# Deeper scan-output ring, shared scratch buffers, and a retuned background schedule in the fused AdaLN / selective-scan / MoE kernel

A Trainium2 kernel in raw Bass, reviewed for correctness before it was run.

## The reference

~~~python
import numpy as np
import jax
import jax.numpy as jnp
def _softmax(x, axis=-1):
    return jax.nn.softmax(x, axis=axis)
def _gelu(x):
    return jax.nn.gelu(x, approximate=True)
def _silu(x):
    return jax.nn.silu(x)
def _sigmoid(x):
    return jax.nn.sigmoid(x)
def _layernorm(x, axis=-1, eps=1e-05):
    m = jnp.mean(x, axis=axis, keepdims=True)
    v = jnp.var(x, axis=axis, keepdims=True)
    return (x - m) / jnp.sqrt(v + eps)
def _scatter_add(tgt, idx, src, axis=0):
    return tgt.at[idx].add(src)
def _segment_sum(src, seg, n):
    return jax.ops.segment_sum(src, seg, n)
kernel_name = 'mk_adaln_d1_jaxref_r4_9f0040'
def setup_inputs(seed: int=0):
    np.random.seed(seed)
    _w = jnp.asarray
    def _L0_attn_setup():
        import jax, jax.numpy as jnp
        import numpy as np
        D_INNER = 256
        STATE = 16
        DT_RANK = 64
        def _combine(carry, nxt):
            a1, b1 = carry
            a2, b2 = nxt
            return (a1 * a2, a2 * b1 + b2)
        key = jax.random.key(seed)
        k_u, k_x, k_dt, k_b = jax.random.split(key, 4)
        u = jax.random.normal(k_u, (2, 512, D_INNER), dtype=jnp.float32)
        A_log = jnp.broadcast_to(jnp.log(jnp.arange(1, STATE + 1, dtype=jnp.float32))[None, :], (D_INNER, STATE))
        W_x = jax.random.normal(k_x, (DT_RANK + 2 * STATE, D_INNER), dtype=jnp.float32) * 0.02
        W_dt = jax.random.normal(k_dt, (D_INNER, DT_RANK), dtype=jnp.float32) * 0.02
        dt_init = jnp.exp(jax.random.uniform(k_b, (D_INNER,), dtype=jnp.float32) * (np.log(0.1) - np.log(0.001)) + np.log(0.001))
        b_dt = dt_init + jnp.log(-jnp.expm1(-dt_init))
        D_param = jnp.ones((D_INNER,), dtype=jnp.float32)
        return {'u': u, 'A_log': A_log, 'W_x': W_x, 'W_dt': W_dt, 'b_dt': b_dt, 'D_param': D_param}
    _L0_attn_in = _L0_attn_setup()
    def _L0_ffn_setup():
        import jax, jax.numpy as jnp
        import numpy as np
        TOP_K = 2
        key = jax.random.key(seed)
        k1, k2, k3 = jax.random.split(key, 3)
        B, S, H, E = (4, 512, 256, 8)
        hidden_states = jax.random.normal(k1, (B, S, H), dtype=jnp.float32)
        Wg = jax.random.normal(k2, (H, E), dtype=jnp.float32) * H ** (-0.5)
        We = jax.random.normal(k3, (E, H, H), dtype=jnp.float32) * H ** (-0.5)
        be = jnp.zeros((E, H), dtype=jnp.float32)
        return {'hidden_states': hidden_states, 'Wg': Wg, 'We': We, 'be': be}
    _L0_ffn_in = _L0_ffn_setup()
    _L0_c = _w((lambda *s: np.random.randn(*s).astype(np.float32) * 0.05)(8, 256))
    _L0_wmod = _w((lambda *s: np.random.randn(*s).astype(np.float32) * 0.05)(256, 6 * 256) * 256 ** (-0.5))
    _d = {'L0_attn_u': _L0_attn_in['u'], 'L0_attn_A_log': _L0_attn_in['A_log'], 'L0_attn_W_x': _L0_attn_in['W_x'], 'L0_attn_W_dt': _L0_attn_in['W_dt'], 'L0_attn_b_dt': _L0_attn_in['b_dt'], 'L0_attn_D_param': _L0_attn_in['D_param'], 'L0_ffn_Wg': _L0_ffn_in['Wg'], 'L0_ffn_We': _L0_ffn_in['We'], 'L0_ffn_be': _L0_ffn_in['be'], 'L0_c': _L0_c, 'L0_wmod': _L0_wmod}
    _x0 = _d['L0_attn_u']
    _d['L0_attn_u'] = jax.random.normal(jax.random.fold_in(jax.random.key(seed), 1), (8, 1024, 256), dtype=_x0.dtype)
    del _x0
    return _d
def reference(L0_attn_u, L0_attn_A_log, L0_attn_W_x, L0_attn_W_dt, L0_attn_b_dt, L0_attn_D_param, L0_ffn_Wg, L0_ffn_We, L0_ffn_be, L0_c, L0_wmod):
    def _L0_attn_ref(u, A_log, W_x, W_dt, b_dt, D_param):
        import jax, jax.numpy as jnp
        import numpy as np
        D_INNER = 256
        STATE = 16
        DT_RANK = 64
        def _combine(carry, nxt):
            a1, b1 = carry
            a2, b2 = nxt
            return (a1 * a2, a2 * b1 + b2)
        N = A_log.shape[1]
        dt_rank = W_dt.shape[1]
        x_dbl = jnp.einsum('bld,ed->ble', u, W_x)
        dt_raw = x_dbl[..., :dt_rank]
        B_sel = x_dbl[..., dt_rank:dt_rank + N]
        C_sel = x_dbl[..., dt_rank + N:]
        dt = jax.nn.softplus(jnp.einsum('blr,dr->bld', dt_raw, W_dt) + b_dt)
        A = -jnp.exp(A_log)
        A_bar = jnp.exp(dt[..., None] * A)
        dB_u = (dt * u)[..., None] * B_sel[:, :, None, :]
        _, h = jax.lax.associative_scan(_combine, (A_bar, dB_u), axis=1)
        y = jnp.einsum('bldn,bln->bld', h, C_sel)
        return y + u * D_param
    def _L0_ffn_ref(hidden_states, Wg, We, be):
        import jax, jax.numpy as jnp
        import numpy as np
        TOP_K = 2
        B, S, H = hidden_states.shape
        T = B * S
        x = hidden_states.reshape(T, H)
        probs = jax.nn.softmax(x @ Wg, axis=-1)
        top_vals, top_idx = jax.lax.top_k(probs, TOP_K)
        gates = top_vals / jnp.sum(top_vals, axis=-1, keepdims=True)
        expert_out = jnp.einsum('th,ehd->etd', x, We) + be[:, None, :]
        tok = jnp.arange(T)[:, None]
        sel = expert_out[top_idx, tok, :]
        out = jnp.sum(gates[..., None] * sel, axis=1)
        return out.reshape(B, S, H)
    x = L0_attn_u
    mod = (_silu(L0_c) @ L0_wmod).reshape(L0_c.shape[0], 6, 1, -1)
    sa, ca, ga, sb, cb, gb = (mod[:, 0], mod[:, 1], mod[:, 2], mod[:, 3], mod[:, 4], mod[:, 5])
    ga = (2 * (ga >= 0) - 1) * jnp.maximum(jnp.abs(ga), 0.25)
    gb = (2 * (gb >= 0) - 1) * jnp.maximum(jnp.abs(gb), 0.25)
    h = _layernorm(x, axis=-1) * (1 + ca) + sa
    x = x + ga * _L0_attn_ref(h, L0_attn_A_log, L0_attn_W_x, L0_attn_W_dt, L0_attn_b_dt, L0_attn_D_param)
    h = _layernorm(x, axis=-1) * (1 + cb) + sb
    x = x + gb * _L0_ffn_ref(h, L0_ffn_Wg, L0_ffn_We, L0_ffn_be)
    return x
_drawn_inputs = setup_inputs
def setup_inputs(seed=0):
    import zlib
    import numpy as np
    out = dict(_drawn_inputs(seed))
    spreads = {'L0_attn_D_param': (1.0, 0.2), 'L0_ffn_be': (0.0, 0.448)}
    factors = {'L0_attn_A_log': 8.0, 'L0_attn_W_x': 5.976, 'L0_attn_W_dt': 8.0, 'L0_attn_b_dt': 7.774}
    for name, (base, spread) in spreads.items():
        noise = np.random.default_rng([zlib.crc32(name.encode()), seed]).standard_normal(out[name].shape)
        drawn = base * np.exp(spread * noise) if base else spread * noise
        out[name] = jnp.asarray(drawn.astype(out[name].dtype))
    for name, factor in factors.items():
        out[name] = (out[name] * factor).astype(out[name].dtype)
    return out
~~~

## The kernel before

This version passed the check below.

~~~python
from contextlib import ExitStack
import concourse.bass as bass
from concourse import mybir
ALU = mybir.AluOpType
ACT = mybir.ActivationFunctionType
AX = mybir.AxisListType
F32 = mybir.dt.float32
F32R = mybir.dt.float32r
NB, L, D, N, R, E = 8, 1024, 256, 16, 64, 8
P, BLK, CH = 128, 8, 512
EPS = 1e-5
SEM_MAX = 1500
class Queue:
    def __init__(self, ctx, nc, name):
        self.ctx, self.nc, self.name = ctx, nc, name
        self.items, self.n, self.k, self.sem = [], SEM_MAX, 0, None
    def do(self, fn, *after):
        if self.n >= SEM_MAX:
            self.sem = self.ctx.enter_context(self.nc.semaphore(f"{self.name}{self.k}"))
            self.k, self.n = self.k + 1, 0
        self.n += 1
        self.items.append((fn, after, self.sem, 1))
        return (self.sem, self.n)
    def dma(self, dst, src, sem, count, *after):
        self.items.append((lambda e: e.dma_start(dst, src), after, sem, 16))
        return (sem, 16 * count)
    def issue(self, eng):
        seen = {}
        for fn, after, sem, by in self.items:
            for s, v in after:
                if seen.get(id(s), 0) < v:
                    eng.wait_ge(s, v)
                    seen[id(s)] = v
            if fn is not None:
                fn(eng).then_inc(sem, by)
def adaln_block(nc, x, A_log, WxT, WdtT, b_dt, D_par, Wg, We, be, cT, wmod, out):
    with ExitStack() as ctx:
        def sb(name, shape, dt=F32):
            return ctx.enter_context(nc.sbuf_tensor(name, shape, dt))
        def sem(name):
            return ctx.enter_context(nc.semaphore(name))
        pe, act, dve, pool, sp = (Queue(ctx, nc, q) for q in ("pe", "act", "dve", "pool", "sp"))
        ps = ctx.enter_context(nc.psum_tensor("ps", [P, 8, CH], F32))
        BR, Y, MB = (0, 1, 2), (3, 4), (5, 6, 7)
        X = sb("X", [P, 3, BLK, D])
        xh = sb("xh", [P, BLK, D])
        hT = sb("hT", [P, 2, 2, L])
        h2T = sb("h2T", [P, 2, L])
        dt = sb("dt", [P, 2, L])
        dtu = sb("dtu", [P, 2, L])
        rows = sb("rows", [R + E, L])
        dtr, gT = rows[0:R], rows[R:R + E]
        S = sb("S", [P, 2, L], F32R)
        Cr = sb("Cr", [P, N, L])
        av = sb("av", [P, 3, CH])
        h = sb("h", [P, 4, L])
        sp_t = sb("sp_t", [P, 3, CH])
        identf = sb("identf", [P, P])
        selE = sb("selE", [P, 2 * N])
        sel = sb("sel", [P, 2 * N], F32R)
        wx = sb("wx", [P, 2, P])
        wrow = sb("wrow", [R + E, D])
        wdt, beb = wrow[0:R], wrow[R:R + E]
        we = sb("we", [P, 2, E, D])
        wg = sb("wg", [P, 2, E])
        wm = Cr[:, 0:3].rearrange("p n l -> p (n l)").rearrange("p (k m) -> p k m", k=2)
        cc = sb("cc", [P, 4, 2, NB])
        An = sb("An", [P, 3, 2, N])
        bd = sb("bd", [P, 2])
        Dp = sb("Dp", [P, 2])
        md = sb("md", [P, 6, 2, NB])
        mt = sb("mt", [P, 2, 2, NB])
        Dga = sb("Dga", [P, 2, NB])
        gbw = sb("gbw", [NB, 3, D])
        gbr = sb("gbr", [P, D])
        dga = sb("dga", [P, 2, 2, P])
        st = sb("st", [P, 2, BLK, 6])
        mv = sb("mv", [P, 2, BLK, 2])
        rs = sb("rs", [P, 2, 3, BLK])
        mhalf = sb("mhalf", [P, BLK])
        ga_t = sb("ga_t", [P, 7, BLK, E])
        gs = sb("gs", [P, 10, BLK])
        iw = sb("iw", [P, BLK, E])
        acc = sb("acc", [P, 2, D])
        s_x = [sem(f"s_x{i}") for i in range(3)]
        s_o = [sem(f"s_o{i}") for i in range(3)]
        s_w = sem("s_w")
        nw = 0
        def loadw(dst, src):
            nonlocal nw
            nw += 1
            return sp.dma(dst, src, s_w, nw)
        def load_x(b, *after):
            return sp.dma(X[:, b % 3], x[b].rearrange("(k p) d -> p k d", p=P), s_x[b % 3], b // 3 + 1, *after)
        ev_x = {0: load_x(0)}
        loadw(cc[:, 0], cT.rearrange("(k p) b -> p k b", p=P))
        loadw(wm, wmod.rearrange("(k p) m -> p k m", p=P))
        loadw(An[:, 0], A_log.rearrange("(k p) n -> p k n", p=P))
        loadw(bd[:], b_dt)
        loadw(Dp[:], D_par)
        wxv = WxT.rearrange("(k p) e -> p k e", p=P)
        loadw(wx[:, :, 0:96], wxv)
        loadw(wx[:, :, 96:128], wxv[:, :, 64:96])
        loadw(wdt, WdtT)
        loadw(wg[:], Wg.rearrange("(k p) e -> p k e", p=P))
        loadw(beb, be)
        loadw(we[:, 0], We[:, 0:P].rearrange("e p d -> p e d"))
        ev_w = loadw(we[:, 1], We[:, P:2 * P].rearrange("e p d -> p e d"))
        ev_x[1] = load_x(1)
        e = pool.do(lambda g: g.memset(identf[:], 0.0))
        ev_id = pool.do(lambda g: g.affine_select(out=identf[:], in_=identf[:], compare_op=ALU.not_equal, fill=1.0,
                                                  base=0, pattern=[[-1, P]], channel_multiplier=1), e)
        e = pool.do(lambda g: g.memset(selE[:], 0.0))
        for off in (64, 96):
            e = pool.do(lambda g, off=off: g.affine_select(out=selE[:], in_=selE[:], compare_op=ALU.not_equal,
                                                           fill=1.0, base=-off, pattern=[[-1, 2 * N]],
                                                           channel_multiplier=1), e)
        ev_sel = act.do(lambda g: g.activation(sel[:], selE[:], ACT.Copy), e)
        pool.do(lambda g: g.memset(mhalf[:], -0.5))
        for k in range(E):
            ev_c = pool.do(lambda g, k=k: g.memset(iw[:, :, k:k + 1], float(E - k)))
        e = act.do(lambda g: g.activation(An[:, 1], An[:, 0], ACT.Exp), ev_w)
        ev_A = dve.do(lambda g: g.tensor_scalar(An[:, 2], An[:, 1], -1.0, None, ALU.mult), e)
        e = act.do(lambda g: g.activation(cc[:, 1], cc[:, 0], ACT.Exp, scale=-1.0), ev_w)
        e = dve.do(lambda g: g.tensor_scalar(cc[:, 2], cc[:, 1], 1.0, None, ALU.add), e)
        e = dve.do(lambda g: g.reciprocal(cc[:, 3], cc[:, 2]), e)
        e = dve.do(lambda g: g.tensor_tensor(cc[:, 1], cc[:, 0], cc[:, 3], ALU.mult), e)
        for m in range(12):
            for k in range(2):
                ev = pe.do(lambda g, m=m, k=k: g.matmul(ps[:, MB[0], m * NB:(m + 1) * NB], wm[:, k, m * P:(m + 1) * P],
                                                        cc[:, 1, k, :], start=(k == 0), stop=(k == 1)), ev_w, e)
        ev_cs = e
        mdf = md[:].rearrange("p j h b -> p (j h b)")
        e = dve.do(lambda g: g.tensor_copy(mdf, ps[:, MB[0], 0:96]), ev)
        m_free = [e, e, e]
        for j in (1, 4):
            e = dve.do(lambda g, j=j: g.tensor_scalar(md[:, j], md[:, j], 1.0, None, ALU.add), e)
        e = dve.do(lambda g: g.scalar_tensor_tensor(out=mt[:, 0], in0=md[:, 2], scalar=-1.0, in1=md[:, 2],
                                                    op0=ALU.mult, op1=ALU.max), e)
        e = dve.do(lambda g: g.tensor_scalar(mt[:, 1], mt[:, 0], 0.25, None, ALU.max), e)
        e = dve.do(lambda g: g.tensor_scalar(mt[:, 0], md[:, 2], 0.0, 2.0, ALU.is_ge, ALU.mult), e)
        e = dve.do(lambda g: g.scalar_tensor_tensor(out=md[:, 2], in0=mt[:, 0], scalar=-1.0, in1=mt[:, 1],
                                                    op0=ALU.add, op1=ALU.mult), e)
        ev_md = dve.do(lambda g: g.tensor_tensor(Dga[:], md[:, 2], Dp[:].unsqueeze(2).to_broadcast([P, 2, NB]),
                                                 ALU.mult), e)
        for k in range(2):
            ev_wm = e = pe.do(lambda g, k=k: g.matmul(ps[0:NB, MB[1], 0:D], cc[:, 1, k, :], wm[:, k, 5 * D:6 * D],
                                                      start=(k == 0), stop=(k == 1)), ev_cs)
        m_free[1] = e = dve.do(lambda g: g.tensor_copy(gbw[:, 2], ps[0:NB, MB[1], 0:D]), e)
        e = dve.do(lambda g: g.scalar_tensor_tensor(out=gbw[:, 0], in0=gbw[:, 2], scalar=-1.0, in1=gbw[:, 2],
                                                    op0=ALU.mult, op1=ALU.max), e)
        e = dve.do(lambda g: g.tensor_scalar(gbw[:, 1], gbw[:, 0], 0.25, None, ALU.max), e)
        e = dve.do(lambda g: g.tensor_scalar(gbw[:, 0], gbw[:, 2], 0.0, 2.0, ALU.is_ge, ALU.mult), e)
        ev_gb = dve.do(lambda g: g.scalar_tensor_tensor(out=gbw[:, 2], in0=gbw[:, 0], scalar=-1.0, in1=gbw[:, 1],
                                                        op0=ALU.add, op1=ALU.mult), e)
        m_next = 0
        def take_m():
            nonlocal m_next
            while m_free[m_next] is None:
                m_next = (m_next + 1) % 3
            s = m_next
            m_next = (m_next + 1) % 3
            fr = m_free[s]
            m_free[s] = None
            return s, MB[s], fr
        def get_m():
            while sum(f is not None for f in m_free) < 2:
                yield 1
            return take_m()
        held, now, UB = set(), 0, 2 * N * 2
        tails, stage = set(), {"tail": "head"}
        def hold(what):
            while what in held:
                yield 1
            held.add(what)
        ev_hT, ev_S, ev_dt, ev_dtu, ev_dga = {}, {}, {}, {}, {}
        free_S, free_dt, free_xh = {}, {}, None
        def norm(src_ready, which, b, src, dst, dst_free):
            nonlocal free_xh
            w = which
            for k in range(BLK):
                dve.do(lambda g, k=k: g.bn_stats(st[:, w, k], src[:, k]), src_ready[k])
                yield
            for k in range(BLK):
                e = dve.do(lambda g, k=k: g.bn_aggr(mv[:, w, k], st[:, w, k]), (dve.sem, dve.n))
            e = dve.do(lambda g: g.tensor_scalar(rs[:, w, 0], mv[:, w, :, 1], EPS, None, ALU.add), e)
            e = pool.do(lambda g: g.tensor_tensor(rs[:, w, 1], rs[:, w, 0], mhalf[:], ALU.pow), e, ev_c)
            yield 4
            e = dve.do(lambda g: g.scalar_tensor_tensor(out=rs[:, w, 2], in0=mv[:, w, :, 0], scalar=-1.0,
                                                        in1=rs[:, w, 1], op0=ALU.mult, op1=ALU.mult), e)
            yield from hold("xh")
            first = free_xh
            ex = []
            for k in range(BLK):
                ex.append(act.do(lambda g, k=k: g.activation(xh[:, k], src[:, k], ACT.Identity,
                                                             bias=rs[:, w, 2, k:k + 1], scale=rs[:, w, 1, k:k + 1]),
                                 e, *([first] if first else [])))
                yield
            evs = {}
            while which == 0 and b >= 2 and b - 2 not in free_hT:
                yield 1
            if which == 0 and b >= 2:
                dst_free = [free_hT[b - 2]]
            for c in range(2):
                for hf in range(2):
                    s, bank, fr = yield from get_m()
                    for q in range(4):
                        k = 4 * c + q
                        e = pe.do(lambda g, k=k, q=q, hf=hf, bank=bank: g.transpose(
                            ps[:, bank, q * P:(q + 1) * P], xh[:, k, hf * P:(hf + 1) * P], identf[:]), ex[k], fr, ev_id)
                    free_xh = e
                    yield 1
                    evs[hf, c] = m_free[s] = act.do(
                        lambda g, hf=hf, c=c, bank=bank: g.activation(
                            dst[:, hf, c * CH:(c + 1) * CH], ps[:, bank], ACT.Identity,
                            bias=md[:, 3 * w, hf, b:b + 1], scale=md[:, 3 * w + 1, hf, b:b + 1]),
                        e, ev_md, *dst_free)
                    yield
            held.discard("xh")
            yield 1
            return evs
        free_hT, free_dga, free_spt = {}, {}, None
        free_dtr, ev_dtr = {}, {}
        def prologue(b):
            w = b % 2
            if b >= 2:
                while b >= 3 and b - 3 not in tails:
                    yield 1
                ev_x[b] = load_x(b, *([out_done[b - 3]] if b >= 3 else []))
                yield 5
            xs = X[:, b % 3]
            evs = yield from norm([ev_x[b]] * BLK, 0, b, xs, hT[:, w], [])
            ev_hT[b] = evs
            ev_dga[b] = {}
            for hf in range(2):
                ev_dga[b][hf] = dve.do(lambda g, hf=hf: g.tensor_scalar(dga[:, w, hf], identf[:], md[:, 2, hf, b:b + 1],
                                                                        None, ALU.mult), ev_id, ev_md,
                                       *([free_dga[b - 2]] if b >= 2 else []))
            ev_S[b], ev_dtr[b] = {}, {}
            for c in range(2):
                cs = slice(c * CH, (c + 1) * CH)
                s, bank, fr = yield from get_m()
                for k in range(2):
                    e = pe.do(lambda g, k=k, cs=cs, bank=bank: g.matmul(ps[:, bank], wx[:, k], hT[:, w, k, cs],
                                                                        start=(k == 0), stop=(k == 1)),
                              evs[k, c], fr, ev_w)
                    yield
                er = ev_dtr[b][c] = act.do(lambda g, cs=cs, bank=bank: g.activation(dtr[:, cs], ps[0:R, bank], ACT.Copy),
                                           e, *([free_dtr[c]] if c in free_dtr else []))
                e = act.do(lambda g, cs=cs, bank=bank: g.activation(S[R:P, w, cs], ps[R:P, bank], ACT.Copy), e,
                           *([free_S[b - 2]] if b >= 2 else []))
                ev_S[b][c] = m_free[s] = dve.do(
                    lambda g, cs=cs, bank=bank: g.tensor_tensor(S[96:P, w, cs], ps[96:P, bank],
                                                                S[96:P, w, cs].bitcast(F32), ALU.subtract), e, er)
                yield
            ev_dt[b], ev_dtu[b] = {}, {}
            while now < (b - 1) * UB + UB // 2:
                yield 1
            yield from delta(b, 0)
        def delta(b, hf):
            nonlocal free_spt
            w = b % 2
            yield from hold("spt")
            for c in range(2):
                cs = slice(c * CH, (c + 1) * CH)
                s, bank, fr = yield from get_m()
                e = free_dtr[c] = pe.do(lambda g, bank=bank, cs=cs: g.matmul(
                    ps[:, bank], wdt[:, hf * P:(hf + 1) * P], dtr[:, cs], start=True, stop=True), ev_dtr[b][c], fr)
                yield 1
                w0 = [free_spt] if free_spt else []
                e = act.do(lambda g, bank=bank: g.activation(sp_t[:, 0], ps[:, bank], ACT.Abs, bias=bd[:, hf:hf + 1]),
                           e, *w0)
                er2 = act.do(lambda g, bank=bank, cs=cs: g.activation(dt[:, hf, cs], ps[:, bank], ACT.Relu,
                                                                      bias=bd[:, hf:hf + 1]),
                             *([free_dt[hf]] if hf in free_dt else []))
                m_free[s] = er2
                yield
                e = act.do(lambda g: g.activation(sp_t[:, 1], sp_t[:, 0], ACT.Exp, scale=-1.0), e)
                e2 = act.do(lambda g: g.activation(sp_t[:, 2], sp_t[:, 1], ACT.Ln, bias=1.0), e)
                e = act.do(lambda g: g.activation(sp_t[:, 0], sp_t[:, 1], ACT.Identity, bias=1.0), e2)
                yield 3
                e = dve.do(lambda g: g.scalar_tensor_tensor(out=sp_t[:, 2], in0=sp_t[:, 0], scalar=-1.0,
                                                            in1=sp_t[:, 2], op0=ALU.add, op1=ALU.subtract), e)
                e = dve.do(lambda g: g.scalar_tensor_tensor(out=sp_t[:, 1], in0=sp_t[:, 2], scalar=-1.0,
                                                            in1=sp_t[:, 1], op0=ALU.mult, op1=ALU.add), e)
                e = dve.do(lambda g, cs=cs: g.tensor_tensor(dt[:, hf, cs], sp_t[:, 1], dt[:, hf, cs], ALU.add), e, er2)
                free_spt = ev_dt[b][hf, c] = e
                ev_dtu[b][hf, c] = dve.do(lambda g, cs=cs: g.tensor_tensor(
                    dtu[:, hf, cs], dt[:, hf, cs], hT[:, w, hf, cs], ALU.mult), e, ev_hT[b][hf, c])
                yield
            held.discard("spt")
        ev_z = {}
        out_done = {}
        acc_free = {}
        free_h2T, free_gT = None, None
        def tail(b):
            nonlocal free_h2T, free_gT
            yield from hold("tail")
            stage["tail"] = "head"
            xs = X[:, b % 3]
            ex2 = []
            for k in range(0, BLK, 2):
                s, bank, fr = yield from get_m()
                for q in range(2):
                    for hf in range(2):
                        e = pe.do(lambda g, k=k, q=q, hf=hf, bank=bank: g.transpose(
                            ps[:, bank, q * D + hf * P:q * D + (hf + 1) * P],
                            hT[:, b % 2, hf, (k + q) * P:(k + q + 1) * P], identf[:]), fr, ev_z[b][hf, k // 4])
                if k == BLK - 2:
                    free_hT[b] = e
                yield 1
                e = m_free[s] = dve.do(lambda g, k=k, bank=bank: g.tensor_tensor(
                    xs[:, k:k + 2].rearrange("p k d -> p (k d)"), ps[:, bank],
                    xs[:, k:k + 2].rearrange("p k d -> p (k d)"), ALU.add), e)
                ex2 += [e, e]
                yield
            evs = yield from norm(ex2, 1, b, xs, h2T, [free_h2T] if free_h2T else [])
            s, bank, fr = yield from get_m()
            for k in range(BLK):
                for hf in range(2):
                    e = pe.do(lambda g, k=k, hf=hf, bank=bank: g.matmul(
                        ps[:, bank, k * E:(k + 1) * E], h2T[:, hf, k * P:(k + 1) * P], wg[:, hf],
                        start=(hf == 0), stop=(hf == 1)), evs[hf, k // 4], fr)
                yield
            yield 1
            lg = ps[:, bank, 0:BLK * E].rearrange("p (k e) -> p k e", e=E)
            T = [ga_t[:, i] for i in range(7)]
            V = [gs[:, i] for i in range(10)]
            def bc(i):
                return V[i].unsqueeze(2).to_broadcast([P, BLK, E])
            def top1(e, src, j, w1, w2, oh):
                e = dve.do(lambda g: g.tensor_reduce(V[j], T[src], AX.X, ALU.max), e)
                e = dve.do(lambda g: g.tensor_tensor(T[w1], T[src], bc(j), ALU.is_equal), e)
                e = dve.do(lambda g: g.tensor_tensor(T[w2], T[w1], iw[:], ALU.mult), e, ev_c)
                e = dve.do(lambda g: g.tensor_reduce(V[j + 1], T[w2], AX.X, ALU.max), e)
                return dve.do(lambda g: g.tensor_tensor(T[oh], T[w2], bc(j + 1), ALU.is_equal), e)
            e = dve.do(lambda g: g.tensor_reduce(V[0], lg, AX.X, ALU.max), e)
            e = dve.do(lambda g: g.tensor_tensor(T[0], lg, bc(0), ALU.subtract), e)
            m_free[s] = e
            e = act.do(lambda g: g.activation(T[1], T[0], ACT.Exp), e)
            yield 2
            e = dve.do(lambda g: g.tensor_reduce(V[1], T[1], AX.X, ALU.add), e)
            e = dve.do(lambda g: g.reciprocal(V[2], V[1]), e)
            e = dve.do(lambda g: g.tensor_tensor(T[0], T[1], bc(2), ALU.mult), e)
            e = top1(e, 0, 3, 1, 2, 3)
            yield
            e = dve.do(lambda g: g.scalar_tensor_tensor(out=T[4], in0=T[3], scalar=-2.0, in1=T[0], op0=ALU.mult,
                                                        op1=ALU.add), e)
            e = top1(e, 4, 5, 1, 2, 5)
            yield
            e = dve.do(lambda g: g.tensor_tensor(T[1], T[3], T[5], ALU.add), e)
            e = dve.do(lambda g: g.tensor_tensor(V[7], V[3], V[5], ALU.add), e)
            e = dve.do(lambda g: g.reciprocal(V[8], V[7]), e)
            e = dve.do(lambda g: g.tensor_tensor(T[2], T[1], T[0], ALU.mult), e)
            eg = dve.do(lambda g: g.tensor_tensor(T[6], T[2], bc(8), ALU.mult), e, *([acc_free["g"]] if "g" in acc_free else []))
            G = T[6]
            egT = []
            for c in range(2):
                yield 2
                s, bank, fr = yield from get_m()
                for q in range(4):
                    k = 4 * c + q
                    e = pe.do(lambda g, k=k, q=q, bank=bank: g.transpose(ps[0:E, bank, q * P:(q + 1) * P], G[:, k],
                                                                         identf[:]), eg, fr)
                yield 1
                e = m_free[s] = act.do(lambda g, c=c, bank=bank: g.activation(
                    gT[:, c * CH:(c + 1) * CH], ps[0:E, bank], ACT.Copy), e, *([free_gT] if free_gT else []))
                egT.append(e)
            s, bank, fr = yield from get_m()
            e = pe.do(lambda g, bank=bank: g.matmul(ps[:, bank, 0:D], identf[0:NB, b:b + 1].to_broadcast([NB, P]),
                                                    gbw[:, 2], start=True, stop=True), ev_gb, fr)
            egb = m_free[s] = act.do(lambda g, bank=bank: g.activation(gbr[:], ps[:, bank, 0:D], ACT.Copy), e,
                                     *([acc_free["g"]] if "g" in acc_free else []))
            prev = egb
            def gate(k, q, s, bank, ready):
                nonlocal prev
                a = acc[:, k % 2]
                if q == 4:
                    e = m_free[s] = dve.do(lambda g: g.tensor_tensor(a, ps[:, bank, 0:D], a, ALU.add), ready, prev)
                    e = dve.do(lambda g: g.tensor_tensor(a, a, gbr[:], ALU.mult), e, egb)
                    e = dve.do(lambda g: g.tensor_tensor(xs[:, k], xs[:, k], a, ALU.add), e)
                    acc_free["g"] = e
                    if k % 4 == 3:
                        k0 = k - 3
                        out_done[b] = sp.dma(out[b, k0 * P:(k0 + 4) * P].rearrange("(k p) d -> p k d", p=P),
                                             xs[:, k0:k0 + 4], s_o[b % 3], 2 * (b // 3) + k // 4 + 1, e)
                    return
                for r in range(2):
                    ex = 2 * q + r
                    if ex == 0:
                        prev = dve.do(lambda g: g.tensor_scalar(a, ps[:, bank, 0:D], G[:, k, 0:1], None, ALU.mult),
                                      ready, eg)
                    else:
                        prev = dve.do(lambda g, r=r, ex=ex: g.scalar_tensor_tensor(
                            out=a, in0=ps[:, bank, r * D:(r + 1) * D], scalar=G[:, k, ex:ex + 1], in1=a,
                            op0=ALU.mult, op1=ALU.add), ready, prev)
                m_free[s] = prev
            stage["tail"] = "ffn"
            pending = None
            for k in range(BLK):
                for q in range(5):
                    s, bank, fr = yield from get_m()
                    if q < 4:
                        for hf in range(2):
                            e = pe.do(lambda g, k=k, q=q, hf=hf, bank=bank: g.matmul(
                                ps[:, bank], h2T[:, hf, k * P:(k + 1) * P],
                                we[:, hf, 2 * q:2 * q + 2].rearrange("p e d -> p (e d)"), start=(hf == 0),
                                stop=(hf == 1)), fr)
                            if hf == 0:
                                if pending:
                                    gate(*pending)
                                pending = None
                                yield
                        free_h2T = e
                    else:
                        e = pe.do(lambda g, k=k, bank=bank: g.matmul(ps[:, bank, 0:D], gT[:, k * P:(k + 1) * P], beb,
                                                                     start=True, stop=True), egT[k // 4], fr)
                        free_gT = e
                        gate(*pending)
                    pending = (k, q, s, bank, e)
                    yield
            yield
            gate(*pending)
            tails.add(b)
            held.discard("tail")
        br_free, a_free, h_free, cr_free, y_free = {}, {}, {}, {}, {}
        ev_br, ev_cr, ev_a, ev_bm, ev_h = {}, {}, {}, {}, {}
        def unit(i):
            b, r = divmod(i, UB)
            return b, r // (2 * N), r // 2 % N, r % 2
        def feed(i):
            b, hf, n, c = unit(i)
            cs, bk = slice(c * CH, (c + 1) * CH), BR[i % 3]
            ev_br[i] = pe.do(lambda g: g.matmul(ps[:, bk], sel[R:P, n:n + 1].to_broadcast([R, P]), S[R:P, b % 2, cs],
                                                start=True, stop=True),
                             ev_S[b][c], ev_sel, *([br_free[bk]] if bk in br_free else []))
            free_S[b] = ev_br[i]
            if hf == 0:
                s, bank, fr = take_m()
                e = pe.do(lambda g: g.matmul(ps[:, bank], sel[R:P, N + n:N + n + 1].to_broadcast([R, P]),
                                             S[R:P, b % 2, cs], start=True, stop=True), fr)
            ev_a[i] = act.do(lambda g: g.activation(av[:, i % 3], dt[:, hf, cs], ACT.Exp,
                                                    scale=An[:, 2, hf, n:n + 1]),
                             ev_dt[b][hf, c], ev_A, *([a_free[i % 3]] if i % 3 in a_free else []))
            free_dt[hf] = ev_a[i]
            if hf == 0:
                ev_cr[n, c] = m_free[s] = act.do(lambda g: g.activation(Cr[:, n, cs], ps[:, bank], ACT.Copy), e,
                                                 ev_wm, *([cr_free[n]] if n in cr_free else []))
        def times_b(i):
            b, hf, n, c = unit(i)
            cs, bk = slice(c * CH, (c + 1) * CH), BR[i % 3]
            ev_bm[i] = dve.do(lambda g: g.tensor_tensor(ps[:, bk], ps[:, bk], dtu[:, hf, cs], ALU.mult), ev_br[i],
                              ev_dtu[b][hf, c])
        def scan(i):
            b, hf, n, c = unit(i)
            cs, bk, slot = slice(c * CH, (c + 1) * CH), BR[i % 3], i // 2 % 4
            init = 0.0 if c == 0 else h[:, slot, CH - 1:CH]
            e = ev_h[i] = dve.do(lambda g: g.tensor_tensor_scan(h[:, slot, cs], av[:, i % 3], ps[:, bk], init,
                                                                ALU.mult, ALU.add), ev_bm[i], ev_a[i],
                                 *([h_free[slot]] if slot in h_free else []), *([ev_h[i - 1]] if c else []))
            br_free[bk] = a_free[i % 3] = e
        ev_sum = {}
        def times_c(i):
            b, hf, n, c = unit(i)
            slot, even = i // 2 % 4, (i // 2 - 1) % 4
            e = pool.do(lambda g: g.tensor_tensor(h[:, slot], h[:, slot], Cr[:, n], ALU.mult), ev_h[i],
                        ev_cr[n, 0], ev_cr[n, 1])
            if hf == 1:
                cr_free[n] = e
            if n % 2:
                ev_sum[i] = h_free[slot] = pool.do(lambda g: g.tensor_tensor(h[:, even], h[:, even], h[:, slot],
                                                                             ALU.add), e)
        def sums(i):
            b, hf, n, c = unit(i)
            w, even = b % 2, (i // 2 - 1) % 4
            for c in range(2):
                e = pe.do(lambda g, c=c: g.matmul(ps[:, Y[c]], dga[:, w, hf], h[:, even, c * CH:(c + 1) * CH],
                                                  start=(n == 1), stop=(n == N - 1)), ev_sum[i], ev_dga[b][hf],
                          *([y_free[c]] if c in y_free else []))
            h_free[even] = free_dga[b] = e
            if n == N - 1:
                return lambda: gated(b, hf, e)
        def gated(b, hf, e):
            for c in range(2):
                z = hT[:, b % 2, hf, c * CH:(c + 1) * CH]
                ev_z.setdefault(b, {})[hf, c] = y_free[c] = dve.do(lambda g, c=c, z=z: g.scalar_tensor_tensor(
                    out=z, in0=z, scalar=Dga[:, hf, b:b + 1], in1=ps[:, Y[c]], op0=ALU.mult, op1=ALU.add), e)
        work = []
        def background(i, quota, credit):
            while True:
                ready = [x for x in work if x[1] <= i and (
                    credit >= 1 if x[2] == "tail" and stage["tail"] == "ffn" else quota >= 1)]
                if not ready:
                    return credit
                x = ready[0]
                if x[2] == "tail" and stage["tail"] == "ffn" and x is first_tail():
                    credit -= 1
                else:
                    quota -= 1
                try:
                    x[1] = i + (next(x[0]) or 0)
                except StopIteration:
                    work.remove(x)
        def first_tail():
            return [x for x in work if x[2] == "tail"][0]
        def finish(pick=None):
            while work and (pick is None or pick in [x[2] for x in work]):
                for x in work:
                    x[1] = 0
                background(0, 8, 2)
            for x in work:
                x[1] = 0
        for _ in prologue(0):
            pass
        for _ in delta(0, 1):
            pass
        total = NB * UB
        late = {}
        feed(0)
        feed(1)
        times_b(0)
        QUOTA, RATE, credit = 3, 1.5, 0.0
        for i in range(total):
            b, hf, n, c = unit(i)
            now = i
            if i % UB == 0:
                if b >= 1:
                    work.append([delta(b, 1), i, "delta"])
                if b + 1 < NB:
                    work.append([prologue(b + 1), i + 4, "prologue"])
            if i % UB == 2 and b >= 1:
                work.append([tail(b - 1), i + 3, "tail"])
            if i % UB == UB // 2 - 3:
                finish("delta")
            if i % UB == UB - 3 and b + 1 < NB:
                finish("prologue")
            if i + 2 < total:
                feed(i + 2)
            if i + 1 < total:
                times_b(i + 1)
            scan(i)
            if c == 1:
                times_c(i)
                if n % 2:
                    late.setdefault(i + 4, []).append(lambda i=i: sums(i))
            for fn in late.pop(i, []):
                f = fn()
                if f:
                    late.setdefault(i + 1, []).append(f)
            credit = background(i, QUOTA, min(credit + RATE, 4))
        for k in sorted(late):
            for fn in late[k]:
                f = fn()
                if f:
                    f()
        finish()
        for _ in tail(NB - 1):
            pass
        for b in range(NB - 3, NB):
            sp.items.append((None, (out_done[b],), None, 0))
        block = ctx.enter_context(nc.Block())
        @block.sync
        def _(eng):
            sp.issue(eng)
        @block.gpsimd
        def _(eng):
            pool.issue(eng)
        @block.scalar
        def _(eng):
            eng.preload_act_table_set("natural_log_exp_and_others")
            act.issue(eng)
        @block.vector
        def _(eng):
            dve.issue(eng)
        @block.tensor
        def _(eng):
            pe.issue(eng)
def kernel(**inputs):
    import numpy as _np
    import concourse.bacc as _bacc
    from concourse import mybir as _mybir
    from concourse.bass_utils import run_bass_kernel_spmd as _run
    a = {k: _np.asarray(v) for k, v in inputs.items()}
    ins = {
        "x": a["L0_attn_u"],
        "A_log": a["L0_attn_A_log"],
        "WxT": a["L0_attn_W_x"].T,
        "WdtT": a["L0_attn_W_dt"].T,
        "b_dt": a["L0_attn_b_dt"].reshape(2, 128).T,
        "D_par": a["L0_attn_D_param"].reshape(2, 128).T,
        "Wg": a["L0_ffn_Wg"],
        "We": a["L0_ffn_We"],
        "be": a["L0_ffn_be"],
        "cT": a["L0_c"].T,
        "wmod": a["L0_wmod"],
    }
    nc = _bacc.Bacc("TRN2", target_bir_lowering=False, num_devices=1)
    arrays, args = {}, []
    for name, v in ins.items():
        v = _np.ascontiguousarray(v)
        arrays[f"in_{name}"] = v
        args.append(nc.dram_tensor(f"in_{name}", v.shape, _mybir.dt.from_np(v.dtype), kind="ExternalInput").ap())
    out = nc.dram_tensor("out_0", (NB, L, D), _mybir.dt.float32, kind="ExternalOutput").ap()
    adaln_block(nc, *args, out)
    r = _run(nc, [arrays], core_ids=[0])
    return r.results[0]["out_0"]
~~~

## The change

The scan output ring `h` grows from four slots to five, so that the scan can run further ahead of the Pool and PE consumers. The SBUF for it comes from folding scratch together: `gbw` and `acc` become single buffers, the statistics tile `st` is shared by both layernorms, and the gates reuse `T[4]`. The background work is re-timed as well. `delta(0, 1)` moves into the main loop, the tail gets priority over the prologue, and QUOTA, RATE and the start units change.

~~~diff
--- before.py
+++ after.py
@@ -6,9 +6,9 @@
 AX = mybir.AxisListType
 F32 = mybir.dt.float32
 F32R = mybir.dt.float32r
 NB, L, D, N, R, E = 8, 1024, 256, 16, 64, 8
-P, BLK, CH = 128, 8, 512
+P, BLK, CH, HS, AS = 128, 8, 512, 5, 3
 EPS = 1e-5
 SEM_MAX = 1500
 class Queue:
     def __init__(self, ctx, nc, name):
@@ -51,10 +51,10 @@
         rows = sb("rows", [R + E, L])
         dtr, gT = rows[0:R], rows[R:R + E]
         S = sb("S", [P, 2, L], F32R)
         Cr = sb("Cr", [P, N, L])
-        av = sb("av", [P, 3, CH])
-        h = sb("h", [P, 4, L])
+        av = sb("av", [P, AS, CH])
+        h = sb("h", [P, HS, L])
         sp_t = sb("sp_t", [P, 3, CH])
         identf = sb("identf", [P, P])
         selE = sb("selE", [P, 2 * N])
         sel = sb("sel", [P, 2 * N], F32R)
@@ -70,19 +70,19 @@
         Dp = sb("Dp", [P, 2])
         md = sb("md", [P, 6, 2, NB])
         mt = sb("mt", [P, 2, 2, NB])
         Dga = sb("Dga", [P, 2, NB])
-        gbw = sb("gbw", [NB, 3, D])
+        gbw = sb("gbw", [NB, D])
         gbr = sb("gbr", [P, D])
         dga = sb("dga", [P, 2, 2, P])
-        st = sb("st", [P, 2, BLK, 6])
+        st = sb("st", [P, BLK, 6])
         mv = sb("mv", [P, 2, BLK, 2])
         rs = sb("rs", [P, 2, 3, BLK])
         mhalf = sb("mhalf", [P, BLK])
-        ga_t = sb("ga_t", [P, 7, BLK, E])
+        ga_t = sb("ga_t", [P, 6, BLK, E])
         gs = sb("gs", [P, 10, BLK])
         iw = sb("iw", [P, BLK, E])
-        acc = sb("acc", [P, 2, D])
+        acc = sb("acc", [P, D])
         s_x = [sem(f"s_x{i}") for i in range(3)]
         s_o = [sem(f"s_o{i}") for i in range(3)]
         s_w = sem("s_w")
         nw = 0
@@ -145,14 +145,14 @@
                                                  ALU.mult), e)
         for k in range(2):
             ev_wm = e = pe.do(lambda g, k=k: g.matmul(ps[0:NB, MB[1], 0:D], cc[:, 1, k, :], wm[:, k, 5 * D:6 * D],
                                                       start=(k == 0), stop=(k == 1)), ev_cs)
-        m_free[1] = e = dve.do(lambda g: g.tensor_copy(gbw[:, 2], ps[0:NB, MB[1], 0:D]), e)
-        e = dve.do(lambda g: g.scalar_tensor_tensor(out=gbw[:, 0], in0=gbw[:, 2], scalar=-1.0, in1=gbw[:, 2],
+        m_free[1] = e = dve.do(lambda g: g.tensor_copy(gbw[:], ps[0:NB, MB[1], 0:D]), e)
+        e = dve.do(lambda g: g.scalar_tensor_tensor(out=acc[0:NB], in0=gbw[:], scalar=-1.0, in1=gbw[:],
                                                     op0=ALU.mult, op1=ALU.max), e)
-        e = dve.do(lambda g: g.tensor_scalar(gbw[:, 1], gbw[:, 0], 0.25, None, ALU.max), e)
-        e = dve.do(lambda g: g.tensor_scalar(gbw[:, 0], gbw[:, 2], 0.0, 2.0, ALU.is_ge, ALU.mult), e)
-        ev_gb = dve.do(lambda g: g.scalar_tensor_tensor(out=gbw[:, 2], in0=gbw[:, 0], scalar=-1.0, in1=gbw[:, 1],
+        e = dve.do(lambda g: g.tensor_scalar(gbr[0:NB], acc[0:NB], 0.25, None, ALU.max), e)
+        e = dve.do(lambda g: g.tensor_scalar(acc[0:NB], gbw[:], 0.0, 2.0, ALU.is_ge, ALU.mult), e)
+        ev_gb = dve.do(lambda g: g.scalar_tensor_tensor(out=gbw[:], in0=acc[0:NB], scalar=-1.0, in1=gbr[0:NB],
                                                         op0=ALU.add, op1=ALU.mult), e)
         m_next = 0
         def take_m():
             nonlocal m_next
@@ -178,12 +178,12 @@
         def norm(src_ready, which, b, src, dst, dst_free):
             nonlocal free_xh
             w = which
             for k in range(BLK):
-                dve.do(lambda g, k=k: g.bn_stats(st[:, w, k], src[:, k]), src_ready[k])
+                dve.do(lambda g, k=k: g.bn_stats(st[:, k], src[:, k]), src_ready[k])
                 yield
             for k in range(BLK):
-                e = dve.do(lambda g, k=k: g.bn_aggr(mv[:, w, k], st[:, w, k]), (dve.sem, dve.n))
+                e = dve.do(lambda g, k=k: g.bn_aggr(mv[:, w, k], st[:, k]), (dve.sem, dve.n))
             e = dve.do(lambda g: g.tensor_scalar(rs[:, w, 0], mv[:, w, :, 1], EPS, None, ALU.add), e)
             e = pool.do(lambda g: g.tensor_tensor(rs[:, w, 1], rs[:, w, 0], mhalf[:], ALU.pow), e, ev_c)
             yield 4
             e = dve.do(lambda g: g.scalar_tensor_tensor(out=rs[:, w, 2], in0=mv[:, w, :, 0], scalar=-1.0,
@@ -323,9 +323,9 @@
                         start=(hf == 0), stop=(hf == 1)), evs[hf, k // 4], fr)
                 yield
             yield 1
             lg = ps[:, bank, 0:BLK * E].rearrange("p (k e) -> p k e", e=E)
-            T = [ga_t[:, i] for i in range(7)]
+            T = [ga_t[:, i] for i in range(6)]
             V = [gs[:, i] for i in range(10)]
             def bc(i):
                 return V[i].unsqueeze(2).to_broadcast([P, BLK, E])
             def top1(e, src, j, w1, w2, oh):
@@ -351,10 +351,10 @@
             e = dve.do(lambda g: g.tensor_tensor(T[1], T[3], T[5], ALU.add), e)
             e = dve.do(lambda g: g.tensor_tensor(V[7], V[3], V[5], ALU.add), e)
             e = dve.do(lambda g: g.reciprocal(V[8], V[7]), e)
             e = dve.do(lambda g: g.tensor_tensor(T[2], T[1], T[0], ALU.mult), e)
-            eg = dve.do(lambda g: g.tensor_tensor(T[6], T[2], bc(8), ALU.mult), e, *([acc_free["g"]] if "g" in acc_free else []))
-            G = T[6]
+            eg = dve.do(lambda g: g.tensor_tensor(T[4], T[2], bc(8), ALU.mult), e, *([acc_free["g"]] if "g" in acc_free else []))
+            G = T[4]
             egT = []
             for c in range(2):
                 yield 2
                 s, bank, fr = yield from get_m()
@@ -367,20 +367,20 @@
                     gT[:, c * CH:(c + 1) * CH], ps[0:E, bank], ACT.Copy), e, *([free_gT] if free_gT else []))
                 egT.append(e)
             s, bank, fr = yield from get_m()
             e = pe.do(lambda g, bank=bank: g.matmul(ps[:, bank, 0:D], identf[0:NB, b:b + 1].to_broadcast([NB, P]),
-                                                    gbw[:, 2], start=True, stop=True), ev_gb, fr)
+                                                    gbw[:], start=True, stop=True), ev_gb, fr)
             egb = m_free[s] = act.do(lambda g, bank=bank: g.activation(gbr[:], ps[:, bank, 0:D], ACT.Copy), e,
                                      *([acc_free["g"]] if "g" in acc_free else []))
             prev = egb
             def gate(k, q, s, bank, ready):
                 nonlocal prev
-                a = acc[:, k % 2]
+                a = acc[:]
                 if q == 4:
                     e = m_free[s] = dve.do(lambda g: g.tensor_tensor(a, ps[:, bank, 0:D], a, ALU.add), ready, prev)
                     e = dve.do(lambda g: g.tensor_tensor(a, a, gbr[:], ALU.mult), e, egb)
                     e = dve.do(lambda g: g.tensor_tensor(xs[:, k], xs[:, k], a, ALU.add), e)
-                    acc_free["g"] = e
+                    acc_free["g"] = prev = e
                     if k % 4 == 3:
                         k0 = k - 3
                         out_done[b] = sp.dma(out[b, k0 * P:(k0 + 4) * P].rearrange("(k p) d -> p k d", p=P),
                                              xs[:, k0:k0 + 4], s_o[b % 3], 2 * (b // 3) + k // 4 + 1, e)
@@ -388,9 +388,9 @@
                 for r in range(2):
                     ex = 2 * q + r
                     if ex == 0:
                         prev = dve.do(lambda g: g.tensor_scalar(a, ps[:, bank, 0:D], G[:, k, 0:1], None, ALU.mult),
-                                      ready, eg)
+                                      ready, eg, prev)
                     else:
                         prev = dve.do(lambda g, r=r, ex=ex: g.scalar_tensor_tensor(
                             out=a, in0=ps[:, bank, r * D:(r + 1) * D], scalar=G[:, k, ex:ex + 1], in1=a,
                             op0=ALU.mult, op1=ALU.add), ready, prev)
@@ -438,11 +438,11 @@
             if hf == 0:
                 s, bank, fr = take_m()
                 e = pe.do(lambda g: g.matmul(ps[:, bank], sel[R:P, N + n:N + n + 1].to_broadcast([R, P]),
                                              S[R:P, b % 2, cs], start=True, stop=True), fr)
-            ev_a[i] = act.do(lambda g: g.activation(av[:, i % 3], dt[:, hf, cs], ACT.Exp,
+            ev_a[i] = act.do(lambda g: g.activation(av[:, i % AS], dt[:, hf, cs], ACT.Exp,
                                                     scale=An[:, 2, hf, n:n + 1]),
-                             ev_dt[b][hf, c], ev_A, *([a_free[i % 3]] if i % 3 in a_free else []))
+                             ev_dt[b][hf, c], ev_A, *([a_free[i % AS]] if i % AS in a_free else []))
             free_dt[hf] = ev_a[i]
             if hf == 0:
                 ev_cr[n, c] = m_free[s] = act.do(lambda g: g.activation(Cr[:, n, cs], ps[:, bank], ACT.Copy), e,
                                                  ev_wm, *([cr_free[n]] if n in cr_free else []))
@@ -452,18 +452,18 @@
             ev_bm[i] = dve.do(lambda g: g.tensor_tensor(ps[:, bk], ps[:, bk], dtu[:, hf, cs], ALU.mult), ev_br[i],
                               ev_dtu[b][hf, c])
         def scan(i):
             b, hf, n, c = unit(i)
-            cs, bk, slot = slice(c * CH, (c + 1) * CH), BR[i % 3], i // 2 % 4
+            cs, bk, slot = slice(c * CH, (c + 1) * CH), BR[i % 3], i // 2 % HS
             init = 0.0 if c == 0 else h[:, slot, CH - 1:CH]
-            e = ev_h[i] = dve.do(lambda g: g.tensor_tensor_scan(h[:, slot, cs], av[:, i % 3], ps[:, bk], init,
+            e = ev_h[i] = dve.do(lambda g: g.tensor_tensor_scan(h[:, slot, cs], av[:, i % AS], ps[:, bk], init,
                                                                 ALU.mult, ALU.add), ev_bm[i], ev_a[i],
                                  *([h_free[slot]] if slot in h_free else []), *([ev_h[i - 1]] if c else []))
-            br_free[bk] = a_free[i % 3] = e
+            br_free[bk] = a_free[i % AS] = e
         ev_sum = {}
         def times_c(i):
             b, hf, n, c = unit(i)
-            slot, even = i // 2 % 4, (i // 2 - 1) % 4
+            slot, even = i // 2 % HS, (i // 2 - 1) % HS
             e = pool.do(lambda g: g.tensor_tensor(h[:, slot], h[:, slot], Cr[:, n], ALU.mult), ev_h[i],
                         ev_cr[n, 0], ev_cr[n, 1])
             if hf == 1:
                 cr_free[n] = e
@@ -471,9 +471,9 @@
                 ev_sum[i] = h_free[slot] = pool.do(lambda g: g.tensor_tensor(h[:, even], h[:, even], h[:, slot],
                                                                              ALU.add), e)
         def sums(i):
             b, hf, n, c = unit(i)
-            w, even = b % 2, (i // 2 - 1) % 4
+            w, even = b % 2, (i // 2 - 1) % HS
             for c in range(2):
                 e = pe.do(lambda g, c=c: g.matmul(ps[:, Y[c]], dga[:, w, hf], h[:, even, c * CH:(c + 1) * CH],
                                                   start=(n == 1), stop=(n == N - 1)), ev_sum[i], ev_dga[b][hf],
                           *([y_free[c]] if c in y_free else []))
@@ -511,26 +511,23 @@
             for x in work:
                 x[1] = 0
         for _ in prologue(0):
             pass
-        for _ in delta(0, 1):
-            pass
         total = NB * UB
         late = {}
         feed(0)
         feed(1)
         times_b(0)
-        QUOTA, RATE, credit = 3, 1.5, 0.0
+        QUOTA, RATE, PRO, credit = 5, 1.75, 10, 0.0
         for i in range(total):
             b, hf, n, c = unit(i)
             now = i
             if i % UB == 0:
-                if b >= 1:
-                    work.append([delta(b, 1), i, "delta"])
-                if b + 1 < NB:
-                    work.append([prologue(b + 1), i + 4, "prologue"])
-            if i % UB == 2 and b >= 1:
-                work.append([tail(b - 1), i + 3, "tail"])
+                work.append([delta(b, 1), i, "delta"])
+            if i % UB == 4 and b >= 1:
+                work.append([tail(b - 1), i, "tail"])
+            if i % UB == PRO and b + 1 < NB:
+                work.append([prologue(b + 1), i, "prologue"])
             if i % UB == UB // 2 - 3:
                 finish("delta")
             if i % UB == UB - 3 and b + 1 < NB:
                 finish("prologue")
~~~

## The check

The check is the build for the chip, then a run in the instruction-level simulator with its race detector on. The run must end, and the outputs must be finite and agree with the reference within bounds. The ways it can end:

A. it passes
B. a data race: two accesses to the same memory (SBUF, PSUM or DRAM) that nothing orders, a PSUM bank conflict among them
C. a semaphore race: a wait that different increments can meet, or an increment or clear that is not ordered with a wait and can change what the wait sees
D. deadlock or hang: instructions wait on each other for ever, whether the build finds the cycle, the simulator stops, or the run times out
E. NaN or inf turns up in an output or on the way
F. wrong values: finite, but they differ from the reference by more than the check allows
G. a read of memory that was never written or still holds another tile's data, or an access out of bounds
H. the build refuses the kernel: no space, an operand or instruction that the hardware rules do not allow, or a check of the builder such as low-precision accumulation
I. the chip stops the program with an error

## The review, before the run

**SBUF space.** The raw per-partition total was 212,016 B. `h` adds 4,096; `gbw` gives back 2,048, `acc` 1,024, `ga_t` 256 and `st` 192, so the new total is 212,592 B. The Trainium skill's SBUF page leaves about 208 KiB (212,992 B) usable. Padding `bd` and `Dp` costs some 48 B, and the builder's constants must fit in what remains. Tight, but it fits.

**`h` ring, mod 5.** `scan`, `times_c` and `sums` all index with the global `i // 2` and `HS`.
- An even-role slot p gets `h_free` in `sums`, at unit 2p+7. An odd-role slot gets it in `times_c`, at 2p+1.
- The next user is p+5, scanning at 2p+10, so the release always exists when the wait is written.
- A slot now alternates roles, but its releases are still recorded in order. Safe.

**Shared `st` (least trust).** Both norms write `st[:, k]` and yield after each `bn_stats`; the eight `bn_aggr` come in one step. If prologue and tail interleave there, the statistics mix and no semaphore objects. Only the schedule separates them.
- Block 1: the tail starts at unit 4 and aggregates at 10. The prologue issues its load at 10, yields 5, and takes statistics from 15.
- The FFN needs 74 steps at 1.75 per unit, so each tail spills into the next block. Tracing credits and blocked `get_m` calls, the old tail ends at units 8, 12, 16, 20, 23 of blocks 2 to 6. The next tail starts one unit later.
- The prologue waits on `b - 3 not in tails`, which is that same tail's end, f. It then yields 5, so it is ready at f+5 (15 in block 2).
- With start s = f+1, the tail spends its full quota of 5 at s+4 (one add, four statistics) and at s+5 (four statistics, then the aggregates). It is earlier in `work`, so the prologue gets nothing until f+7. In block 2 the tail aggregates at 14, before the prologue's 15.
- `finish("delta")` at unit 29 zeroes every delay and could cut the yield of 5 short. In block 6 the prologue is already due at 28, and the tail uses all the quota at 28 and 29. Separated.

**Single `acc`.** The `ex == 0` write now waits `prev`, and the q == 4 branch sets `acc_free["g"] = prev = e`, the last reader of `a`. Across tails, `eg` and `egb` wait `acc_free["g"]`. Safe.

**`acc`/`gbr` as setup scratch.** Each DVE step waits the previous one. ACT overwrites `gbr` only after the PE matmul that waits `ev_gb`. Safe.

**`G = T[4]`.** Its last use as a top-2 source is before `eg` in the chain. The next tail's first write to `T[4]` has no `acc_free` wait. However, DVE has already waited on `prev` in the last gate, and on PE work issued after the transposes of G; `hold("tail")` serialises tails. Safe.

**Tail start at unit 4.** `ev_z[b][1, c]` comes from `gated`. `sums(64b-1)` runs at unit 3, `gated` is queued for unit 4, and `late.pop(i)` precedes `background`. It exists just in time.

**`delta(0, 1)` in the loop.** It ends at unit 8; `feed(32)` needs it at 30 and `finish("delta")` runs at 29. The prologue's later `dtr` write waits `free_dtr`. Safe.

**PSUM banks.** `get_m` leaves one bank for `feed`, and prologue and delta never request a second bank while holding one, so the generators cannot starve. Every release event is the last reader's.

**X and hT reuse.** The load waits `out_done[b - 3]`, and the hT writes wait `free_hT[b - 2]`. The tail sets the latter before it needs `xh`, so holding `xh` is harmless.

**Deadlock and semaphores.** Every wait names an event emitted earlier, so no cycle exists. DVE and PE each roll over once at 1,500; ACT and Pool do not. Each semaphore still has one incrementing queue.

**Numerics.** The arithmetic and its order are unchanged.

Chances: A 86%, B 3%, C 1%, D 1%, E 1%, F 3%, G 1%, H 4%, I 0%.

Forecast: A.

## The result

The version passed the check.

## An earlier try

An earlier version of this change failed with a data race:

~~~text
RaceCondition: Single-core race (core 0)
WRITE(acc) without proper synchronization with prior op READ(acc) which is DVE instruction #372, but this WRITE is only synchronized with DVE instructions through #371.
Prior Instruction I-4321 : DVE TensorTensor wait:S[dve0]>=371 out=[dt.float32@X_set:[[6144, 128], [1, 256]]] in=[dt.float32@X_set:[[6144, 128], [1, 256]], dt.float32@acc_set:[[256, 128], [1, 256]]] op=AluOpType.add  update:S[dve0]++1
Current Instruction I-4326 : DVE TensorScalarPtr wait:S[pe0]>=374 out=[dt.float32@acc_set:[[256, 128], [1, 256]]] in=[dt.float32@ps_set+2560:[[4096, 128], [1, 256]], dt.float32@ga_t_set+264:[[384, 128], [1, 1]]] op0=AluOpType.mult reverse0=False op1=AluOpType.bypass reverse1=False apply_transpose=False is_tensor_scalar_addr=False is_scalar_tensor_tensor=False is_tensor_tensor_scan=False negate_second_output=False  update:S[dve0]++1
~~~

From that version to this one:

~~~diff
--- before.py
+++ after.py
@@ -379,7 +379,7 @@
                     e = m_free[s] = dve.do(lambda g: g.tensor_tensor(a, ps[:, bank, 0:D], a, ALU.add), ready, prev)
                     e = dve.do(lambda g: g.tensor_tensor(a, a, gbr[:], ALU.mult), e, egb)
                     e = dve.do(lambda g: g.tensor_tensor(xs[:, k], xs[:, k], a, ALU.add), e)
-                    acc_free["g"] = e
+                    acc_free["g"] = prev = e
                     if k % 4 == 3:
                         k0 = k - 3
                         out_done[b] = sp.dma(out[b, k0 * P:(k0 + 4) * P].rearrange("(k p) d -> p k d", p=P),
@@ -389,7 +389,7 @@
                     ex = 2 * q + r
                     if ex == 0:
                         prev = dve.do(lambda g: g.tensor_scalar(a, ps[:, bank, 0:D], G[:, k, 0:1], None, ALU.mult),
-                                      ready, eg)
+                                      ready, eg, prev)
                     else:
                         prev = dve.do(lambda g, r=r, ex=ex: g.scalar_tensor_tensor(
                             out=a, in0=ps[:, bank, r * D:(r + 1) * D], scalar=G[:, k, ex:ex + 1], in1=a,
~~~

## Which parts matter

Each of these was run through the same check:

- the change without its part at lines 81 to 185 (from `ga_t = sb("ga_t", [P, 7, BLK, E])`) of the kernel before: was refused by the build ("AssertionError: ran out of SBUF while allocating tensor acc (dt.float32[128, 2, 256]); need 2048B, have 960B (base=228384, top=229344) /   line 601, in kernel: adaln_block(nc, *args, out) /   line 84, in adaln_block: acc = sb("acc", [P, 2, D])")
- the change without its part at lines 327 to 371 (from `T = [ga_t[:, i] for i in range(7)]`) of the kernel before: was refused by the build ("IndexError: index 6 for dimension 1 is out of range [0, 6) for [128, 6, 8, 8]. Note bass does not support negative indexing. /   line 601, in kernel: adaln_block(nc, *args, out) /   line 547, in adaln_block: credit = background(i, QUOTA, min(credit + RATE, 4))")

## Why

Three things in particular could have broken this version: the single `acc`, the SBUF budget and the order in which background work is emitted.

**Single `acc`.** The earlier try decides this. It failed because the `ex == 0` write to `acc` was unordered with the read of `acc` in the `xs[:, k]` add.
- The message places it. `ga_t_set+264` is 4·64 + 8, so it is `G` for k = 1, ex = 0. The read writes `X_set` at offset 0, so it is k = 0 of a block in slot 0.
- DVE count 372 is too low for block 3, since the scan path alone adds 128 per block. So it is block 0.
- In that try the write waited only `ready, eg`, and DVE had been waited on only through #371. The read was #372.
- Two lines close the gap: `acc_free["g"] = prev = e` and `ready, eg, prev`. `prev` is now the tick of the last reader of `a`, and the next row's first write waits for it.
- Across tails, `eg` and `egb` both wait `acc_free["g"]`.
- With two slots, the old kernel had a whole row's chain of DVE waits between a read and the reuse of its slot.

**SBUF.** With the part from line 81 left out, the build refused: "need 2048B, have 960B (base=228384, top=229344)".
- In this version `ga_t` is 256 B smaller, so the base before `acc` is 228,128 and 1,216 B remain. `acc` takes 1,024 and leaves 192.
- A two-slot `acc` would still not fit beside the smaller `ga_t`.
- Leaving out the part from line 327 gives "index 6 for dimension 1 is out of range [0, 6)". The move of `G` to `T[4]` and the smaller `ga_t` must go together.

**Shared `st`.** Within one norm, the first `bn_aggr` waits `(dve.sem, dve.n)`, the tick before it. The `tensor_scalar` into `rs[:, w, 0]` then waits the last `bn_aggr`, so a later norm's `bn_stats` cannot overtake those reads. Nothing in `norm` stops the statistics steps of two norms from interleaving; only the emission order does. Python fixes that order at build time, so the pass covers this exact schedule. Other values of QUOTA, RATE or PRO could mix the statistics and give wrong values (not run).

**`h` ring.** For an even-role pair p, `sums` records the release at unit 2p+7, and pair p+5 scans at 2p+10. With three slots the next scan would come at 2p+6, before the release is recorded (not run). An index left at `% 4` in `sums` would feed the PE the wrong slot (not run).

**Start times.** `sums(64b-1)` runs at unit 3 of block b and queues `gated` for unit 4. `late.pop(i)` runs before `background`, so `ev_z` exists when the tail first runs. A tail run at unit 3 could find no entry for hf = 1 (not run). `finish("delta")` at unit 29 emits whatever is left of `delta(0, 1)`, before `feed(32)` at unit 30.

**`T[4]` and setup scratch.** The `T[4]` write in the next tail follows DVE waits that already cover the old readers of `G`. ACT overwrites `gbr` only after the matmul that waits `ev_gb`.

The evidence does not settle which schedule constants matter, whether `st` had to be shared, or whether the fifth slot saves time. None of these was run apart. Sharing `st` saved 192 B, exactly the space left over, so by these numbers a separate `st` might just have fitted (not run).

## On a chip

The Trainium skill's ScalarE page measures `exp` off by up to 165 ULP, which could matter where two experts' probabilities nearly tie. Nothing shown says whether the simulator models that, and no chip run or timing is shown.

## The review in hindsight

The forecast was right. The step that decided it is in the `acc` paragraph: "The `ex == 0` write now waits `prev`, and the q == 4 branch sets `acc_free["g"] = prev = e`". Those are the two edits that separate this version from the earlier try that raced.

The review's SBUF sum also holds. Its 212,592 B and its 48 B of padding agree with the tool's addresses once 16 KiB of scratch, 128 B below and 32 B at the top are allowed for. It stopped at "Tight, but it fits" and left the builder's constants as a condition. The allocator message puts the margin at 192 B.

It gave least trust to `st`, where no run shown failed; the earlier try had failed at `acc`. On `st` it traced only whether two norms interleave. It did not name what keeps a later `bn_stats` from overwriting statistics still being read: the `rs[:, w, 0]` step that waits the last `bn_aggr`. That is a gap in the argument, and it did not change the outcome. Its unit-by-unit trace of tail ends is neither confirmed nor contradicted by any run.

## What to carry to other kernels

When a double buffer becomes a single one, find the last reader of the old contents on each engine that reads them and make the next first write wait on those readers' events, unless an earlier wait or explicit drain on the writing engine already covers them; this holds even when reader and writer run on the same engine. The earlier try raced for lack of exactly that wait. When scratch is shrunk to pay for a larger ring, add up the bytes to the allocator's own limit and change the size and every index into it together, as the two refused builds show.
